# A change to a kernel

A Trainium2 kernel in raw Bass. Each change is traced through the code before it is run; then its result is given, and at the end why.

## The inputs

From the reference program:

~~~python
kernel_name = 'mk_gnn_ffn_d2_gnn_r16_0528b3'
~~~

The reference program's inputs, by name, type and shape:

~~~text
x: float32 [3125, 256]
src: int32 [50000]
dst: int32 [50000]
edge_type_16: int32 [50000]
edge_weight1: float32 [50000, 1]
L0_gnn_weight: float32 [16, 256, 256]
L0_ffn_gate_w: float32 [256, 16]
L0_ffn_gate_b: float32 [16]
L0_ffn_w1: float32 [16, 256, 512]
L0_ffn_w2: float32 [16, 256, 512]
L0_ffn_w3: float32 [16, 512, 256]
L1_gnn_W1: float32 [256, 256]
L1_gnn_a_src1: float32 [8, 32]
L1_gnn_a_dst1: float32 [8, 32]
L1_gnn_b1: float32 [256]
L1_gnn_W2: float32 [256, 256]
L1_gnn_a_src2: float32 [8, 32]
L1_gnn_a_dst2: float32 [8, 32]
L1_gnn_b2: float32 [256]
L1_ffn_sW1: float32 [256, 256]
L1_ffn_sb1: float32 [256]
L1_ffn_sW2: float32 [256, 128]
L1_ffn_sb2: float32 [128]
L1_ffn_sW3: float32 [128, 256]
L1_ffn_sb3: float32 [256]
L1_ffn_eW1: float32 [4, 256, 128]
L1_ffn_eb1: float32 [4, 128]
L1_ffn_eW2: float32 [4, 128, 64]
L1_ffn_eb2: float32 [4, 64]
L1_ffn_eW3: float32 [4, 64, 256]
L1_ffn_eb3: float32 [4, 256]
L1_ffn_gW: float32 [256, 4]
L1_ffn_gb: float32 [4]
~~~

## The kernel

This version passes the check below. Parts that the changes do not touch are left out, as marked.

~~~python
from contextlib import ExitStack
import concourse.bass as bass
from concourse import mybir
F32 = mybir.dt.float32
BF16 = mybir.dt.bfloat16
I32 = mybir.dt.int32
U32 = mybir.dt.uint32
ALU = mybir.AluOpType
ACT = mybir.ActivationFunctionType
AX = mybir.AxisListType.X
P = 128
N = 3125
NT = 25
NP = NT * P
E = 50000
ET = 391
S = 416
NS = NT + 1
D = 256
R = 16
BIG = 1.0e30
CH = 32
NCH = S // CH
HW = 33
MSG = 8 * HW
ROW = MSG + 8
HID = 512
MT = (2 * NP + R * (P - 1)) // P
class Engine:
    def __init__(self, sem):
        self.sem = sem
        self.n = 0
        self.ops = []
    def put(self, fn, *args, after=(), sig=True, **kw):
        if sig:
            self.n += 1
        self.ops.append((fn, args, kw, tuple(after), (self.sem, 1) if sig else None))
        return (self.sem, self.n)
    def dma(self, fn, stream, *args, after=(), **kw):
        stream.n += 16
        self.ops.append((fn, args, kw, tuple(after), (stream.sem, 16)))
        return (stream.sem, stream.n)
    def last(self):
        return (self.sem, self.n)
    def play(self, eng):
        seen = {}
        for fn, args, kw, after, inc in self.ops:
            for sem, v in after:
                if v > seen.get(id(sem), 0):
                    eng.wait_ge(sem, v)
                    seen[id(sem)] = v
            ins = fn(*args, **kw)
            if inc is not None:
                ins.then_inc(*inc)
class Stream:
    def __init__(self, sem):
        self.sem = sem
        self.n = 0
    def done(self):
        return (self.sem, self.n)
def build(nc, a, out):
    with ExitStack() as ctx:
        def sb(name, shape, dt=F32):
            return ctx.enter_context(nc.sbuf_tensor(name, shape, dt))
        def stream(name):
            return Stream(ctx.enter_context(nc.semaphore(name)))
        PE, DVE, AC, PL, SP = (Engine(ctx.enter_context(nc.semaphore("s_" + n)))
                               for n in ("pe", "dve", "act", "pool", "sp"))
        vec, act, ten, pool, sync = nc.vector, nc.scalar, nc.tensor, nc.gpsimd, nc.sync
        B = [ctx.enter_context(nc.psum_tensor(f"bank{i}", [P, 512], F32)) for i in range(8)]
        XG = nc.dram_tensor("xg", [MT * P, D], F32, kind="Internal").ap()
        YG = nc.dram_tensor("yg", [MT * P, D], F32, kind="Internal").ap()
        TR = nc.dram_tensor("tr", [NP * R, D], F32, kind="Internal").ap()
        HT = [nc.dram_tensor(f"ht{i}", [NP, ROW], F32, kind="Internal").ap() for i in range(2)]
        SE = {k: nc.dram_tensor("se_" + k, [ET, P], F32 if k == "nrm" else I32, kind="Internal").ap()
              for k in ("src", "dst", "rel", "nrm")}
        RD = nc.dram_tensor("rd", [S, P], F32, kind="Internal").ap()
        DLD = nc.dram_tensor("dld", [S, P], BF16, kind="Internal").ap()
        X = sb("X", [P, NS, D])
        XT = sb("XT", [P, 2, NP])
        ident = sb("ident", [P, P])
        iorow = sb("iorow", [P, P])
        iocol = sb("iocol", [P, 1])
        epsc = sb("epsc", [P, 1])
        ioi = sb("ioi", [P, P], I32)
        idx1T = sb("idx1T", [P, 512], I32)
        srcT = sb("srcT", [P, 512], I32)
        nrmT = sb("nrmT", [P, 512])
        dlT = sb("dlT", [P, 512])
        laT = sb("laT", [P, 512])
        doff = {m: sb(f"doff{m}", [1, S], I32) for m in (8, 48, D, MSG)}
        bns = sb("bns", [P, 4, 6])
        mv = sb("mv", [P, NT, 2])
        rstd = sb("rstd", [P, NT])
        xn = sb("xn", [P, 4, D])
        ARENA = 33500
        arena = sb("arena", [P, ARENA])
        top = [0]
        def take(n, shape=None, dt=F32):
            v = arena[:, top[0]:top[0] + n]
            top[0] += n
            assert top[0] <= ARENA, top[0]
            return v if dt == F32 else v.bitcast(dt)
        s_x = stream("d_x")
        s_x2 = stream("d_x2")
        s_out = stream("d_out")
        def everyone():
            return [q.last() for q in (PE, DVE, AC, PL, SP)]
        c0 = PL.put(pool.memset, ident[:, :], 0.0)
        c1 = PL.put(pool.affine_select, out=ident[:, :], in_=ident[:, :], compare_op=ALU.not_equal, fill=1.0,
                    base=0, pattern=[[-1, P]], channel_multiplier=1, after=[c0])
        c2 = PL.put(pool.iota, ioi[:, :], [[1, P]], base=0, channel_multiplier=0)
        k1 = DVE.put(vec.tensor_copy, iorow[:, :], ioi[:, :], after=[c2])
        c3 = PL.put(pool.iota, ioi[:, 0:1], [[0, 1]], base=0, channel_multiplier=1, after=[k1])
        k2 = DVE.put(vec.tensor_copy, iocol[:, :], ioi[:, 0:1], after=[c3])
        c4 = PL.put(pool.iota, ioi[:, 0:4], [[P, 4]], base=0, channel_multiplier=1, after=[k2])
        k3 = DVE.put(vec.memset, epsc[:, :], 1e-5)
        xz = DVE.put(vec.memset, X[:, NT - 1:NS, :], 0.0)
        const = [c1, k1, k2, k3]
        x_main = SP.dma(sync.dma_start, s_x, X[:, 0:NT - 1, :],
                        a["x"][0:(NT - 1) * P, :].rearrange("(t p) d -> p t d", p=P))
        x_tail = SP.dma(sync.dma_start, s_x2, X[0:N - (NT - 1) * P, NT - 1, :], a["x"][(NT - 1) * P:N, :], after=[xz])
        free = [None] * 8
        def fr(b):
            return [free[b]] if free[b] else []
        def transpose_into_xt(i, src, ready, reuse):
            b = 6 + i % 2
            PE.put(ten.transpose, B[b][:, 0:P], src[:, 0:P], ident[:, :], after=[ready] + fr(b) + const, sig=False)
            t = PE.put(ten.transpose, B[b][:, P:2 * P], src[:, P:2 * P], ident[:, :])
            free[b] = AC.put(act.copy, XT[:, :, i * P:(i + 1) * P], B[b][:, 0:2 * P].rearrange("p (k c) -> p k c", k=2),
                             after=[t] + reuse)
            return t, free[b]
        xn_free = [None] * 4
        def layernorm(after, keep=None):
            reuse = [PE.last()]
            ag = None
            bs = [None] * 4
            for i in range(NT):
                st = DVE.put(vec.bn_stats, bns[:, i % 4, :], X[:, i, :], after=after + [t for t in [bs[i % 4]] if t])
                ag = bs[i % 4] = DVE.put(vec.bn_aggr, mv[:, i, :], bns[:, i % 4, :], after=[st])
            sq = AC.put(act.activation, rstd[:, :], mv[:, :, 1], ACT.Sqrt, bias=epsc[:, 0:1], after=[ag] + const)
            rc = DVE.put(vec.reciprocal, rstd[:, :], rstd[:, :], after=[sq])
            done = None
            for i in range(NT):
                w = [t for t in [xn_free[i % 4]] if t and keep is None]
                dst = xn[:, i % 4, :] if keep is None else keep[:, i, :]
                n = DVE.put(vec.tensor_scalar, dst, X[:, i, :], mv[:, i, 0:1], rstd[:, i:i + 1],
                            ALU.subtract, ALU.mult, after=[rc] + w)
                tp, done = transpose_into_xt(i, dst, n, reuse)
                if keep is None:
                    xn_free[i % 4] = tp
            return done
# ... lines 153 to 216 left out
        mm = None
# ... lines 218 to 226 left out
        free[0] = ct
# ... lines 228 to 235 left out
        free[1] = u
# ... lines 237 to 258 left out
        for g in range(4):
            q3 = DVE.put(vec.tensor_scalar, dl[:, g, :], rows["dst"][:, g, :], d128[:, g:g + 1], None, ALU.subtract,
                         after=[d_ok])
        q4 = DVE.put(vec.tensor_copy, dlb, dl, after=[q3])
        DVE.put(vec.memset, ne[:, :, 0:1], 1.0)
        DVE.put(vec.memset, ne[:, :, P:P + 1], 1.0)
        q5 = DVE.put(vec.tensor_tensor, ne[:, :, 1:P], dl[:, :, 1:P], dl[:, :, 0:P - 1], ALU.not_equal)
        q6 = DVE.put(vec.tensor_scalar, rr, ne[:, :, 0:P], -BIG, None, ALU.mult, after=[q5])
        tabs = [(i1, idx1T, q1), (sf, srcT, q2), (rows["nrm"], nrmT, got), (dl, dlT, q3), (ne[:, :, 1:P + 1], laT, q5)]
        tab = {}
        for n, (src, dst, ok) in enumerate(tabs):
            b = 2 + n % 4
            for g in range(4):
                mm = PE.put(ten.transpose, B[b][:, g * P:(g + 1) * P], src[:, g, :], ident[:, :],
                            after=[ok] + fr(b) + const)
            tab[n] = free[b] = DVE.put(vec.tensor_copy, dst[:, :], B[b][:, :], after=[mm])
        s_dl = stream("d_dl")
        for src, dst, ok in ((rr, RD, q6), (dlb, DLD, q4)):
            SP.dma(sync.dma_start, s_dl, dst[0:3 * P, :].rearrange("(g p) c -> p g c", p=P), src[:, 0:3, :], after=[ok])
            SP.dma(sync.dma_start, s_dl, dst[3 * P:S, :], src[0:S - 3 * P, 3, :])
        steps_ok = s_dl.done()
        def reg_bank(eng, name):
            return [[eng.alloc_register(f"{name}{k}_{i}") for i in range(16)] for k in range(2)]
        class Offsets:
            def __init__(self, queue, eng, mult, most):
                self.q, self.eng, self.mult, self.most = queue, eng, mult, most
            def load(self, s0, after=()):
                bank = regs[self.q][(s0 // 16) % 2]
                self.q.put(self.eng.load, bank, doff[self.mult][0:1, s0:s0 + 16], sig=False, after=after)
            def at(self, s):
                r = regs[self.q][(s // 16) % 2][s % 16]
                return self.eng.snap(r, min_val=0, max_val=self.most)
        regs = {DVE: reg_bank(vec, "rv"), PE: reg_bank(ten, "rp")}
        NG = 8
        Gr = take(NG * D).rearrange("p (n d) -> p n d", n=NG)
        OHr = take(NG * P).rearrange("p (n d) -> p n d", n=NG)
        s_g = [stream(f"d_g{i}") for i in range(NG)]
        xf = X[:, :, :].rearrange("p t d -> p (t d)")
        xo = Offsets(DVE, vec, D, (NS - 1) * D)
        mmt = [None] * NG
        gts = {}
        addt = [None] * 8
        last_add = [DVE.last()]
        ready = [tab[0], tab[2], tab[3]] + tr_done
        def add_x(s, bank):
            def go():
                o = xf[:, bass.ds(xo.at(s), D)]
                return vec.tensor_tensor(o, o, bank[:, 0:D], ALU.add)
            return go
        LAG = 3
        for s in range(S + LAG):
            if s < S:
                n = s % NG
                w = [mmt[n]] if mmt[n] else []
                g = PL.dma(pool.indirect_dma_start, s_g[n], Gr[:, n, :], None, TR,
                           bass.IndirectOffsetOnAxis(ap=idx1T[:, s:s + 1], axis=0), after=ready + w)
                oh = DVE.put(vec.tensor_scalar, OHr[:, n, :], iorow[:, :], dlT[:, s:s + 1], nrmT[:, s:s + 1],
                             ALU.is_equal, ALU.mult, after=w + [tab[2], tab[3]])
                mmt[n] = PE.put(ten.matmul, B[n][:, 0:D], OHr[:, n, :], Gr[:, n, :], start=True, stop=True,
                                after=[g, oh] + fr(n))
                gts[s] = mmt[n]
            if s >= LAG:
                q = s - LAG
                if q % 16 == 0:
                    xo.load(q, after=[offs])
                n = q % NG
                last_add[0] = free[n] = DVE.put(add_x(q, B[n]), after=[gts[q], last_add[0]])
        x1 = last_add[0]
        quiet = everyone() + [x1]
        top[0] = base0
        XN = take(NT * D).rearrange("p (t d) -> p t d", t=NT)
# ... lines 330 to 346 left out
        A_ = take(NT * R)
# ... lines 348 to 360 left out
        NW = 3
# ... lines 362 to 369 left out
        YB = [take(2 * D).rearrange("p (k d) -> p k d", k=2) for _ in range(4)]
# ... lines 371 to 383 left out
        free[0] = v
        def softmax(x, w, tmp, after):
            v = DVE.put(vec.tensor_reduce, tmp[:, :, 0], x, AX, ALU.max, after=after)
            v = DVE.put(vec.tensor_tensor, x, x, tmp[:, :, 0:1].to_broadcast([P, NT, w]), ALU.subtract, after=[v])
            v = AC.put(act.activation, x, x, ACT.Exp, after=[v])
            v = DVE.put(vec.tensor_reduce, tmp[:, :, 0], x, AX, ALU.add, after=[v])
            v = DVE.put(vec.reciprocal, tmp[:, :, 1], tmp[:, :, 0], after=[v])
            return DVE.put(vec.tensor_tensor, x, x, tmp[:, :, 1:2].to_broadcast([P, NT, w]), ALU.mult, after=[v])
        def top2(x, after):
            v = None
            for i in range(NT):
                v = DVE.put(vec.max, m8[:, i, :], x[:, i, :], after=after)
            for i in range(NT):
                v = DVE.put(vec.max_index, i8[:, i, :], m8[:, i, :], x[:, i, :], after=[v])
            return DVE.put(vec.tensor_copy, i8f, i8, after=[v])
        def spread(w, wide, dst, tmp, after):
            io = iorow[:, 0:wide].rearrange("p (o r) -> p o r", o=1).to_broadcast([P, NT, wide])
            u = []
            for j, o in enumerate((dst, tmp)):
                v = DVE.put(vec.tensor_tensor, o, io, i8f[:, :, j:j + 1].to_broadcast([P, NT, wide]), ALU.is_equal, after=after)
                u.append(DVE.put(vec.tensor_tensor, o, o, w[:, :, j:j + 1].to_broadcast([P, NT, wide]), ALU.mult, after=[v]))
            return DVE.put(vec.tensor_tensor, dst, dst, tmp, ALU.add, after=u)
# ... lines 406 to 420 left out
        free[2] = v
# ... lines 422 to 429 left out
        v2 = DVE.put(vec.tensor_tensor, inc, inc, totT, ALU.subtract, after=[v])
# ... lines 431 to 434 left out
        free[1] = v
# ... lines 436 to 457 left out
        def weights(j, n, dst):
            def go():
                e = sync.snap(rsp[(j // 16) % 2][j % 16], min_val=0, max_val=R - 1)
                return sync.dma_start(dst.rearrange("p (o k) h -> p o k h", o=1), wv[n][:, bass.ds(e, 1), :, :])
            return go
        w_free = [None] * NW
        g_free = [None] * NW
        ew, xg = {}, {}
        def opt(t):
            return [t] if t else []
        def load_tile(j):
            b = j % NW
            if j % 16 == 0:
                SP.put(sync.load, rsp[(j // 16) % 2], eji[0:1, j:j + 16], sig=False, after=[ej_ok])
            for n, W in enumerate((W1, W2, W3)):
                ew[j] = SP.dma(weights(j, n, W[b]), s_ew[b], after=opt(w_free[b]) + [ej_ok] + quiet)
        def load_rows(j):
            b = j % NW
            xg[j] = SP.dma(sync.dma_start, s_xg[b], XGt[b], XG[j * P:(j + 1) * P, :], after=[sc] + opt(g_free[b]))
# ... lines 477 to 482 left out
        def turn(j):
            b, c = j % NW, j % 2
            for k in range(2):
                t = PE.put(ten.transpose, B[6 + c][:, k * P:(k + 1) * P], XGt[b][:, k * P:(k + 1) * P], ident[:, :],
                           after=[xg[j]] + fr(6 + c))
            g_free[b] = t
            xt_ok[j] = free[6 + c] = AC.put(act.copy, xTt[c], B[6 + c][:, 0:2 * P].rearrange("p (k c) -> p k c", k=2),
                                            after=[t] + opt(xt_free[c]) + quiet)
            if j + NW < MT:
                load_rows(j + NW)
        def up(j):
            b, c = j % NW, j % 2
            for bank, W in ((c, W1), (2 + c, W2)):
                for h in range(4):
                    for k in range(2):
                        mm = PE.put(ten.matmul, B[bank][:, h * P:(h + 1) * P], W[b][:, k, h * P:(h + 1) * P], xTt[c][:, k, :],
                                    start=(k == 0), stop=(k == 1), after=[ew[j], xt_ok[j]] + fr(bank), sig=(h == 3 and k == 1))
                if bank == c:
                    sl = free[bank] = AC.put(act.activation, sil[c], B[bank][:, :], ACT.Silu, after=[mm] + opt(sil_free[c]) + quiet)
            xt_free[c] = mm
            hid_ok[j] = free[2 + c] = sil_free[c] = DVE.put(vec.tensor_tensor, hid[c], sil[c], B[2 + c][:, :], ALU.mult,
                                                            after=[mm, sl] + opt(hid_free[c]))
        def down(j):
            b, c = j % NW, j % 2
            for h in range(4):
                mm = PE.put(ten.matmul, B[4 + c][:, 0:D], hid[c][:, h * P:(h + 1) * P], W3[b][:, h, :],
                            start=(h == 0), stop=(h == 3), after=[hid_ok[j]] + fr(4 + c), sig=(h == 3))
            hid_free[c] = w_free[b] = mm
            y = free[4 + c] = DVE.put(vec.tensor_copy, yst[c], B[4 + c][:, 0:D], after=[mm] + opt(y_free[c]))
            y_free[c] = AC.dma(act.dma_start, s_yg[c], YG[j * P:(j + 1) * P, :], yst[c], after=[y])
            if j + NW < MT:
                load_tile(j + NW)
# ... lines 515 to 521 left out
        down(MT - 1)
        s_yb = [stream(f"d_yb{i}") for i in range(4)]
        yb_free = [None] * 4
        for i in range(NT):
            b = i % 4
            for k in range(2):
                g = PL.dma(pool.indirect_dma_start, s_yb[b], YB[b][:, k, :], None, YG,
                           bass.IndirectOffsetOnAxis(ap=posi[:, k, i:i + 1], axis=0),
                           after=y_free + opt(yb_free[b]) + [pos_ok] + quiet)
            v = DVE.put(vec.scalar_tensor_tensor, X[:, i, :], YB[b][:, 0, :], m8[:, i, 0:1], X[:, i, :], ALU.mult, ALU.add,
                        after=[g, gate])
            v = yb_free[b] = DVE.put(vec.scalar_tensor_tensor, X[:, i, :], YB[b][:, 1, :], m8[:, i, 1:2], X[:, i, :],
                                     ALU.mult, ALU.add, after=[v])
        xt = layernorm([DVE.last()])
        top[0] = base0
        rep = take(2 * NCH * P).rearrange("p (g c) -> p g c", c=P)
        ACC = take(NS * MSG)
        acc3 = ACC.rearrange("p (n c) -> p n c", c=HW)
        wx = take(2 * 272).rearrange("p (k c) -> p k c", k=2)
        bb = take(D)
        tad = take(NS * 8)
        M = take(NS * 8)
        Mo = take(NS * 8)
        ln_ = take(NS * 8)
        lo_ = take(NS * 8)
        ft = take(NS * 8)
        TB = take(NS * 24, dt=BF16)
        TB3 = TB.rearrange("p (n c) -> p n c", c=48)
        tmid = take(NS * 8)
        G = [take(CH * ROW).rearrange("p (s c) -> p s c", c=ROW) for _ in range(2)]
        OH = XT[:, 0:2, :].rearrange("p k n -> p (k n)")[:, 0:CH * P].rearrange("p (s c) -> p s c", c=P)
        OT = XT[:, 0:2, :].rearrange("p k n -> p (k n)")[:, CH * P:CH * P + CH * P // 2].bitcast(BF16)
        g1 = G[1].rearrange("p s c -> p (s c)")
        hst = g1[:, 0:4 * ROW].rearrange("p (b c) -> p b c", b=4)
        avb = g1[:, 4 * ROW:4 * ROW + 2 * D].rearrange("p (s c) -> p s c", s=2)
        wtmp = g1[:, 4 * ROW + 2 * D:4 * ROW + 3 * D]
        AS = take(256).rearrange("p (g c) -> p g c", g=2)
        SC = take(256).rearrange("p (g c) -> p g c", g=2)
        SM = take(CH * 9).rearrange("p (s c) -> p s c", c=9)
        VV = take(CH * 8).rearrange("p (s c) -> p s c", c=8)
        vp = take(CH)
        EE = take(CH * 8).rearrange("p (s c) -> p s c", c=8)
        LL = take(CH * 8).rearrange("p (s c) -> p s c", c=8)
        EX = take(CH * 8).rearrange("p (s c) -> p s c", c=8)
        O = G[0].rearrange("p s c -> p (s c)")[:, 0:5 * D].rearrange("p (t c) -> p t c", c=D)
        O2 = G[0].rearrange("p s c -> p (s c)")[:, 5 * D:10 * D].rearrange("p (t c) -> p t c", c=D)
        s_rep = stream("d_rep")
        s_gat = [stream(f"d_gat{i}") for i in range(2)]
        s_ot = stream("d_ot")
        s_ht = [stream(f"d_ht{i}") for i in range(4)]
        s_gp = stream("d_gp")
        quiet = everyone() + [xt]
        rep_in = None
        for g in range(2 * NCH):
            rep_in = SP.dma(sync.dma_start, s_rep, rep[:, g, :],
                            RD[g * 16:(g + 1) * 16, :].rearrange("s (o c) -> s o c", o=1).to_broadcast([16, 8, P]),
                            after=quiet + [steps_ok])
        mo_ = Offsets(DVE, vec, 8, (NS - 1) * 8)
        ao_ = Offsets(DVE, vec, MSG, (NS - 1) * MSG)
        to_ = Offsets(PE, ten, 48, (NS - 1) * 48)
        def max_m(s, j):
            def go():
                o = M[:, bass.ds(mo_.at(s), 8)]
                return vec.tensor_tensor(o, o, VV[:, j, :], ALU.max)
            return go
        def add_acc(s, bank):
            def go():
                o = ACC[:, bass.ds(ao_.at(s), MSG)]
                return vec.tensor_tensor(o, o, bank[:, 0:MSG], ALU.add)
            return go
        def expand(s, j, b, k):
            def go():
                t = TB[:, bass.ds(to_.at(s), 48)][:, 16 * k:16 * k + 16]
                return ten.matmul(B[5][:, 16 * j:16 * j + 16], OT[:, j * P:(j + 1) * P], t,
                                  start=(k == 0), stop=(k == 2))
            return go
        def leaky(dst, src, after):
            return DVE.put(vec.scalar_tensor_tensor, dst, src, 0.2, src, ALU.mult, ALU.max, after=after)
        def gat(layer, xt, quiet):
            W, asrc, adst, bias = (a[f"L1_gnn_{n}{layer + 1}"] for n in ("W", "a_src", "a_dst", "b"))
            SP.dma(sync.dma_start, s_gp, wx[:, :, 0:D], W.rearrange("(k p) c -> p k c", p=P), after=quiet)
            for n, v in enumerate((asrc, adst)):
                SP.dma(sync.dma_start, s_gp, avb[:, n, :],
                       v.rearrange("h c -> (h c)").rearrange("(o c) -> o c", o=1).to_broadcast([P, D]))
            SP.dma(sync.dma_start, s_gp, bb, bias.rearrange("(o c) -> o c", o=1).to_broadcast([P, D]))
            p_in = s_gp.done()
            v = None
            for k in range(2):
                for n in range(2):
                    v = DVE.put(vec.tensor_tensor, wtmp, wx[:, k, 0:D], avb[:, n, :], ALU.mult,
                                after=[p_in] + ([v] if v else quiet))
                    v = DVE.put(vec.tensor_reduce, wx[:, k, D + 8 * n:D + 8 * n + 8],
                                wtmp.rearrange("p (h c) -> p h c", h=8), AX, ALU.add, after=[v])
            wx_ok = v
            z1 = DVE.put(vec.memset, tad[:, NT * 8:NS * 8], 0.0, after=quiet)
            z2 = DVE.put(vec.memset, hst, 1.0, after=quiet)
            DVE.put(vec.memset, ACC, 0.0)
            minit = DVE.put(vec.memset, M, -BIG)
            hfree = [None] * 4
            ad_ok = None
            for i in range(NT):
                b = i % 4
                for k in range(2):
                    mm = PE.put(ten.matmul, B[b][:, 0:272], XT[:, k, i * P:(i + 1) * P], wx[:, k, :],
                                start=(k == 0), stop=(k == 1), after=[xt, wx_ok] + fr(b), sig=(k == 1))
                w = [t for t in [hfree[b]] if t]
                AC.put(act.copy, hst[:, b, 0:MSG].rearrange("p (h c) -> p h c", c=HW)[:, :, 0:32],
                       B[b][:, 0:D].rearrange("p (h c) -> p h c", c=32), after=[mm, z2] + w)
                cp = AC.put(act.copy, hst[:, b, MSG:ROW], B[b][:, D:D + 8])
                ad_ok = free[b] = AC.put(act.copy, tad[:, i * 8:(i + 1) * 8], B[b][:, D + 8:D + 16], after=[z1])
                hfree[b] = SP.dma(sync.dma_start, s_ht[b], HT[layer][i * P:(i + 1) * P, :], hst[:, b, :], after=[cp])
            ht_ok = [s.done() for s in s_ht]
            ad3 = tad.rearrange("p (n h) -> p n h", h=8)
            def split(src, c, after):
                s3 = src.rearrange("p (n h) -> p n h", h=8)
                m3 = tmid.rearrange("p (n h) -> p n h", h=8)
                v = DVE.put(vec.tensor_copy, TB3[:, :, c:c + 8], s3, after=after)
                v = DVE.put(vec.tensor_tensor, m3, s3, TB3[:, :, c:c + 8], ALU.subtract, after=[v])
                v = DVE.put(vec.tensor_copy, TB3[:, :, c + 16:c + 24], m3, after=[v])
                v = DVE.put(vec.tensor_tensor, m3, m3, TB3[:, :, c + 16:c + 24], ALU.subtract, after=[v])
                return DVE.put(vec.tensor_copy, TB3[:, :, c + 32:c + 40], m3, after=[v])
            sp_ad = split(tad, 0, [ad_ok])
            use = [None, None]
            oh_free = None
            ot_free = None
            exp_last = None
            for c in range(NCH):
                b = c % 2
                w = [use[b]] if use[b] else quiet
                for j in range(CH):
                    s = c * CH + j
                    g_in = PL.dma(pool.indirect_dma_start, s_gat[b], G[b][:, j, :], None, HT[layer],
                                  bass.IndirectOffsetOnAxis(ap=srcT[:, s:s + 1], axis=0), after=ht_ok + w)
                w = [ot_free] if ot_free else ht_ok
                ot_in = SP.dma(sync.dma_start, s_ot, OT,
                               DLD[c * CH:(c + 1) * CH, :].rearrange("s c -> (s c)").rearrange("(o n) -> o n", o=1)
                               .to_broadcast([P, CH * P]), after=w)
                ot = DVE.put(vec.tensor_scalar, OT, OT, iocol[:, 0:1], None, ALU.is_equal, after=[ot_in])
                oh = DVE.put(vec.tensor_tensor, OH,
                             dlT[:, c * CH:(c + 1) * CH].rearrange("p (s o) -> p s o", o=1).to_broadcast([P, CH, P]),
                             iorow[:, :].rearrange("p (o c) -> p o c", o=1).to_broadcast([P, CH, P]), ALU.is_equal,
                             after=([oh_free] if oh_free else ht_ok))
                cp = DVE.put(vec.tensor_copy, AS.rearrange("p g (s h) -> p (g s) h", h=8), G[b][:, :, MSG:ROW], after=[g_in])
                sms = None
                scs = []
                for g in range(2):
                    tp = PE.put(ten.transpose, B[4][:, g * P:(g + 1) * P], AS[:, g, :], ident[:, :], after=[cp] + fr(4))
                for g in range(2):
                    scs.append(DVE.put(vec.tensor_tensor_scan, SC[:, g, :], rep[:, 2 * c + g, :], B[4][:, g * P:(g + 1) * P],
                                       -BIG, ALU.add, ALU.max, after=[tp, rep_in]))
                for g in range(2):
                    tp = PE.put(ten.transpose, B[7][:, g * P:(g + 1) * P], SC[:, g, :], ident[:, :], after=scs + fr(7))
                la = laT[:, c * CH:(c + 1) * CH].rearrange("p (s o) -> p s o", o=1)
                sm1 = DVE.put(vec.tensor_tensor, SM[:, :, 0:8], B[7][:, 0:256].rearrange("p (s h) -> p s h", h=8),
                              la.to_broadcast([P, CH, 8]), ALU.mult, after=[tp])
                free[4], free[7] = scs[1], sm1
                sm2 = DVE.put(vec.tensor_copy, SM[:, :, 8:9], la)
                for j in range(CH):
                    mm = PE.put(ten.matmul, B[6][:, 9 * j:9 * j + 9], OH[:, j, :], SM[:, j, :], start=True, stop=True,
                                after=[oh, sm1, sm2] + fr(6), sig=(j == CH - 1))
                pm = B[6][:, 0:9 * CH].rearrange("p (s c) -> p s c", c=9)
                v = DVE.put(vec.tensor_scalar, vp, pm[:, :, 8], -1.0, BIG, ALU.add, ALU.mult, after=[mm])
                vv = free[6] = DVE.put(vec.tensor_tensor, VV, pm[:, :, 0:8],
                                       vp.rearrange("p (s o) -> p s o", o=1).to_broadcast([P, CH, 8]), ALU.add, after=[v])
                mx = DVE.put(vec.tensor_copy, Mo, M, after=[minit])
                mx = vv if vv[1] > mx[1] else mx
                for j in range(CH):
                    s = c * CH + j
                    if s % 16 == 0:
                        mo_.load(s)
                    mx = DVE.put(max_m(s, j), after=[mx])
                v = DVE.put(vec.tensor_tensor, lo_, Mo, tad, ALU.add, after=[mx, sp_ad])
                v1 = leaky(lo_, lo_, [v])
                v = DVE.put(vec.tensor_tensor, ln_, M, tad, ALU.add, after=[mx] + ([exp_last] if exp_last else []))
                v2 = leaky(ln_, ln_, [v])
                v = DVE.put(vec.tensor_tensor, ft, lo_, ln_, ALU.subtract, after=[v1, v2])
                fx = AC.put(act.activation, ft, ft, ACT.Exp, after=[v])
                sp = split(ln_, 8, [v2] + ([exp_last] if exp_last else []))
                for j in range(CH):
                    s = c * CH + j
                    if s % 16 == 0:
                        to_.load(s)
                    for k in range(3):
                        mm = PE.put(expand(s, j, b, k), after=[sp, ot] + fr(5), sig=(j == CH - 1 and k == 2))
                exp_last = ot_free = mm
                pe = B[5][:, :].rearrange("p (s c) -> p s c", c=16)
                rs = DVE.put(vec.tensor_tensor, acc3, acc3,
                             ft.rearrange("p (n o) -> p n o", o=1).to_broadcast([P, NS * 8, HW]), ALU.mult,
                             after=[fx, DVE.last()])
                v = DVE.put(vec.tensor_tensor, EE, G[b][:, :, MSG:ROW], pe[:, :, 0:8], ALU.add, after=[mm])
                v = leaky(LL, EE, [v])
                v = DVE.put(vec.tensor_tensor, EE, LL, pe[:, :, 8:16], ALU.subtract, after=[v])
                free[5] = v
                v = DVE.put(vec.tensor_scalar, EE, EE, 0.0, None, ALU.min, after=[v])
                ex = AC.put(act.activation, EX, EE, ACT.Exp, after=[v])
                gm = G[b][:, :, 0:MSG].rearrange("p s (h c) -> p s h c", c=HW)
                ms = DVE.put(vec.tensor_tensor, gm, gm, EX.rearrange("p s (h o) -> p s h o", o=1).to_broadcast([P, CH, 8, HW]),
                             ALU.mult, after=[ex])
                ad = rs
                for j in range(CH):
                    s = c * CH + j
                    n = j % 4
                    mm = PE.put(ten.matmul, B[n][:, 0:MSG], OH[:, j, :], G[b][:, j, 0:MSG], start=True, stop=True,
                                after=[ms] + fr(n))
                    if s % 16 == 0:
                        ao_.load(s)
                    ad = free[n] = DVE.put(add_acc(s, B[n]), after=[mm, ad])
                use[b] = oh_free = mm
            return ad
        def heads(t0, t1, dst, after):
            k = t1 - t0
            num = acc3[:, t0 * 8:t1 * 8, 0:32]
            v = DVE.put(vec.tensor_tensor, dst.rearrange("p t (h c) -> p (t h) c", c=32), num,
                        ft[:, t0 * 8:t1 * 8].rearrange("p (n o) -> p n o", o=1).to_broadcast([P, 8 * k, 32]), ALU.mult,
                        after=after)
            return DVE.put(vec.tensor_tensor, dst, dst, bb.rearrange("p (o c) -> p o c", o=1).to_broadcast([P, k, D]),
                           ALU.add, after=[v])
        def denominators(after):
            v = DVE.put(vec.tensor_scalar, ft, acc3[:, :, 32], 1e-16, None, ALU.add, after=after)
            return DVE.put(vec.reciprocal, ft, ft, after=[v])
        ad = gat(0, xt, quiet)
        den = denominators([ad])
        v = PE.last()
        for t0 in range(0, NT, 5):
            v = heads(t0, t0 + 5, O, [den, v])
            v1 = DVE.put(vec.tensor_scalar, O2, O, 0.0, None, ALU.min, after=[v])
            v1 = AC.put(act.activation, O2, O2, ACT.Exp, after=[v1])
            v = DVE.put(vec.scalar_tensor_tensor, O, O, 0.0, O2, ALU.max, ALU.add, after=[v1])
            v = DVE.put(vec.tensor_scalar, O, O, -1.0, None, ALU.add, after=[v])
            for i in range(t0, t0 + 5):
                tp, xt = transpose_into_xt(i, O[:, i - t0, :], v, [])
            v = tp
        ad = gat(1, xt, everyone() + [xt])
        den = denominators([ad])
        v = DVE.last()
        for t0 in range(0, NT, 5):
            v = heads(t0, t0 + 5, O, [den, v])
            v = DVE.put(vec.tensor_tensor, X[:, t0:t0 + 5, :], X[:, t0:t0 + 5, :], O, ALU.add, after=[v])
        xt = layernorm([v])
        quiet = everyone() + [xt]
        top[0] = base0
        s_fw = stream("d_fw")
        def load(view, src, **kw):
            return SP.dma(sync.dma_start, s_fw, view, src, after=quiet, **kw)
        sW1 = take(2 * D).rearrange("p (k c) -> p k c", k=2)
# ... lines 767 to 830 left out
        for tc in range(7):
            n0 = tc * 512
            nn = min(512, NP - n0)
            hb = tc % 2
            def layer(dst, parts, lhs, rhs, bias, after, width=P):
                nonlocal nb
                b = nb % 4
                nb += 1
                for k in range(parts):
                    mm = PE.put(ten.matmul, B[b][0:width, 0:nn], lhs(k), rhs(k), start=(k == 0), stop=(k == parts - 1),
                                after=[w_in] + after + fr(b), sig=(k == parts - 1))
                free[b] = AC.put(act.activation, dst, B[b][0:width, 0:nn], ACT.Relu, bias=bias, after=[mm])
                return mm, free[b]
            def xr(k):
                return XT[:, k, n0:n0 + nn]
# ... lines 846 to 882 left out
        def _(eng):
            SP.play(eng)
            eng.wait_ge(s_out.sem, s_out.n)
        @block.gpsimd
        def _(eng):
            PL.play(eng)
        @block.scalar
        def _(eng):
            AC.play(eng)
        @block.tensor
        def _(eng):
            PE.play(eng)
        @block.vector
        def _(eng):
            DVE.play(eng)
_INS = ['x', 'src', 'dst', 'edge_type_16', 'edge_weight1', 'L0_gnn_weight', 'L0_ffn_gate_w', 'L0_ffn_gate_b',
# ... lines 899 to 902 left out
def kernel(**inputs):
# ... lines 904 to 908 left out
    for name in _INS:
        v = _np.ascontiguousarray(inputs[name])
        arrays[f"in_{name}_dram"] = v
        aps[name] = nc.dram_tensor(f"in_{name}_dram", v.shape, mybir.dt.from_np(v.dtype), kind="ExternalInput").ap()
    out = nc.dram_tensor("out_0_dram", (N, D), F32, kind="ExternalOutput").ap()
# ... lines 914 to 917 left out
~~~

## The check

Each version is built for the chip and then run in the instruction-level simulator with its race detector on. The run must end, and the outputs must be finite and agree with the reference within bounds. A version can fail by a data race, a semaphore race, a deadlock, NaN or inf, wrong values, a read of memory that it has not written, or a refusal by the build. The simulator fills memory that was never written with NaN and refuses most reads of bytes that still belong to an earlier tile.

## Change 1, to the kernel above

~~~diff
--- before.py
+++ after.py
@@ -93,7 +93,7 @@
         mv = sb("mv", [P, NT, 2])
         rstd = sb("rstd", [P, NT])
         xn = sb("xn", [P, 4, D])
-        ARENA = 33500
+        ARENA = 34300
         arena = sb("arena", [P, ARENA])
         top = [0]
         def take(n, shape=None, dt=F32):
@@ -283,12 +283,12 @@
             def __init__(self, queue, eng, mult, most):
                 self.q, self.eng, self.mult, self.most = queue, eng, mult, most
             def load(self, s0, after=()):
-                bank = regs[self.q][(s0 // 16) % 2]
+                bank = regs[self.q, self.mult == 8][(s0 // 16) % 2]
                 self.q.put(self.eng.load, bank, doff[self.mult][0:1, s0:s0 + 16], sig=False, after=after)
             def at(self, s):
-                r = regs[self.q][(s // 16) % 2][s % 16]
+                r = regs[self.q, self.mult == 8][(s // 16) % 2][s % 16]
                 return self.eng.snap(r, min_val=0, max_val=self.most)
-        regs = {DVE: reg_bank(vec, "rv"), PE: reg_bank(ten, "rp")}
+        regs = {(DVE, False): reg_bank(vec, "rv"), (DVE, True): reg_bank(vec, "rm"), (PE, False): reg_bank(ten, "rp")}
         NG = 8
         Gr = take(NG * D).rearrange("p (n d) -> p n d", n=NG)
         OHr = take(NG * P).rearrange("p (n d) -> p n d", n=NG)
@@ -534,22 +534,24 @@
                                      ALU.mult, ALU.add, after=[v])
         xt = layernorm([DVE.last()])
         top[0] = base0
-        rep = take(2 * NCH * P).rearrange("p (g c) -> p g c", c=P)
+        rep = [take(2 * P).rearrange("p (g c) -> p g c", c=P) for _ in range(2)]
         ACC = take(NS * MSG)
         acc3 = ACC.rearrange("p (n c) -> p n c", c=HW)
         wx = take(2 * 272).rearrange("p (k c) -> p k c", k=2)
         bb = take(D)
         tad = take(NS * 8)
         M = take(NS * 8)
-        Mo = take(NS * 8)
         ln_ = take(NS * 8)
-        lo_ = take(NS * 8)
+        Mo = take(8)
+        lo_ = take(8)
+        fc = take(8)
         ft = take(NS * 8)
         TB = take(NS * 24, dt=BF16)
         TB3 = TB.rearrange("p (n c) -> p n c", c=48)
         tmid = take(NS * 8)
         G = [take(CH * ROW).rearrange("p (s c) -> p s c", c=ROW) for _ in range(2)]
-        OH = XT[:, 0:2, :].rearrange("p k n -> p (k n)")[:, 0:CH * P].rearrange("p (s c) -> p s c", c=P)
+        OH = [XT[:, 0:2, :].rearrange("p k n -> p (k n)")[:, 0:CH * P].rearrange("p (s c) -> p s c", c=P),
+              take(CH * P).rearrange("p (s c) -> p s c", c=P)]
         OT = XT[:, 0:2, :].rearrange("p k n -> p (k n)")[:, CH * P:CH * P + CH * P // 2].bitcast(BF16)
         g1 = G[1].rearrange("p s c -> p (s c)")
         hst = g1[:, 0:4 * ROW].rearrange("p (b c) -> p b c", b=4)
@@ -565,20 +567,26 @@
         EX = take(CH * 8).rearrange("p (s c) -> p s c", c=8)
         O = G[0].rearrange("p s c -> p (s c)")[:, 0:5 * D].rearrange("p (t c) -> p t c", c=D)
         O2 = G[0].rearrange("p s c -> p (s c)")[:, 5 * D:10 * D].rearrange("p (t c) -> p t c", c=D)
-        s_rep = stream("d_rep")
+        s_rep = [stream(f"d_rep{i}") for i in range(2)]
         s_gat = [stream(f"d_gat{i}") for i in range(2)]
         s_ot = stream("d_ot")
         s_ht = [stream(f"d_ht{i}") for i in range(4)]
         s_gp = stream("d_gp")
         quiet = everyone() + [xt]
-        rep_in = None
-        for g in range(2 * NCH):
-            rep_in = SP.dma(sync.dma_start, s_rep, rep[:, g, :],
-                            RD[g * 16:(g + 1) * 16, :].rearrange("s (o c) -> s o c", o=1).to_broadcast([16, 8, P]),
-                            after=quiet + [steps_ok])
         mo_ = Offsets(DVE, vec, 8, (NS - 1) * 8)
         ao_ = Offsets(DVE, vec, MSG, (NS - 1) * MSG)
         to_ = Offsets(PE, ten, 48, (NS - 1) * 48)
+        def keep_m(s):
+            return lambda: vec.tensor_copy(Mo, M[:, bass.ds(mo_.at(s), 8)])
+        def old_m(s):
+            return lambda: vec.tensor_tensor(lo_, Mo, tad[:, bass.ds(mo_.at(s), 8)], ALU.add)
+        def drop_m(s):
+            return lambda: vec.tensor_tensor(fc, lo_, ln_[:, bass.ds(mo_.at(s), 8)], ALU.subtract)
+        def rescale(s):
+            def go():
+                o = ACC[:, bass.ds(ao_.at(s), MSG)].rearrange("p (h c) -> p h c", c=HW)
+                return vec.tensor_tensor(o, o, fc.rearrange("p (h o) -> p h o", o=1).to_broadcast([P, 8, HW]), ALU.mult)
+            return go
         def max_m(s, j):
             def go():
                 o = M[:, bass.ds(mo_.at(s), 8)]
@@ -589,7 +597,7 @@
                 o = ACC[:, bass.ds(ao_.at(s), MSG)]
                 return vec.tensor_tensor(o, o, bank[:, 0:MSG], ALU.add)
             return go
-        def expand(s, j, b, k):
+        def expand(s, j, k):
             def go():
                 t = TB[:, bass.ds(to_.at(s), 48)][:, 16 * k:16 * k + 16]
                 return ten.matmul(B[5][:, 16 * j:16 * j + 16], OT[:, j * P:(j + 1) * P], t,
@@ -642,92 +650,147 @@
                 return DVE.put(vec.tensor_copy, TB3[:, :, c + 32:c + 40], m3, after=[v])
             sp_ad = split(tad, 0, [ad_ok])
             use = [None, None]
-            oh_free = None
-            ot_free = None
-            exp_last = None
-            for c in range(NCH):
+            ot_free = [None]
+            rep_free = [None, None]
+            g_in, ot_in, rep_in, oh_ok, ot_ok = {}, {}, {}, {}, {}
+            tok = {}
+            last_max = [minit]
+            last_add = [minit]
+            def fetch(c):
                 b = c % 2
-                w = [use[b]] if use[b] else quiet
+                w = opt(use[b]) + ht_ok + quiet
                 for j in range(CH):
                     s = c * CH + j
-                    g_in = PL.dma(pool.indirect_dma_start, s_gat[b], G[b][:, j, :], None, HT[layer],
-                                  bass.IndirectOffsetOnAxis(ap=srcT[:, s:s + 1], axis=0), after=ht_ok + w)
-                w = [ot_free] if ot_free else ht_ok
-                ot_in = SP.dma(sync.dma_start, s_ot, OT,
-                               DLD[c * CH:(c + 1) * CH, :].rearrange("s c -> (s c)").rearrange("(o n) -> o n", o=1)
-                               .to_broadcast([P, CH * P]), after=w)
-                ot = DVE.put(vec.tensor_scalar, OT, OT, iocol[:, 0:1], None, ALU.is_equal, after=[ot_in])
-                oh = DVE.put(vec.tensor_tensor, OH,
-                             dlT[:, c * CH:(c + 1) * CH].rearrange("p (s o) -> p s o", o=1).to_broadcast([P, CH, P]),
-                             iorow[:, :].rearrange("p (o c) -> p o c", o=1).to_broadcast([P, CH, P]), ALU.is_equal,
-                             after=([oh_free] if oh_free else ht_ok))
-                cp = DVE.put(vec.tensor_copy, AS.rearrange("p g (s h) -> p (g s) h", h=8), G[b][:, :, MSG:ROW], after=[g_in])
-                sms = None
-                scs = []
+                    g_in[c] = PL.dma(pool.indirect_dma_start, s_gat[b], G[b][:, j, :], None, HT[layer],
+                                     bass.IndirectOffsetOnAxis(ap=srcT[:, s:s + 1], axis=0), after=w)
                 for g in range(2):
-                    tp = PE.put(ten.transpose, B[4][:, g * P:(g + 1) * P], AS[:, g, :], ident[:, :], after=[cp] + fr(4))
+                    rep_in[c] = SP.dma(sync.dma_start, s_rep[b], rep[b][:, g, :],
+                                       RD[c * CH + g * 16:c * CH + (g + 1) * 16, :].rearrange("s (o c) -> s o c", o=1)
+                                       .to_broadcast([16, 8, P]), after=opt(rep_free[b]) + quiet + [steps_ok])
+                ot_in[c] = SP.dma(sync.dma_start, s_ot, OT,
+                                  DLD[c * CH:(c + 1) * CH, :].rearrange("s c -> (s c)").rearrange("(o n) -> o n", o=1)
+                                  .to_broadcast([P, CH * P]), after=opt(ot_free[0]) + ht_ok)
+            def masks(c):
+                b = c % 2
+                ot_ok[c] = DVE.put(vec.tensor_scalar, OT, OT, iocol[:, 0:1], None, ALU.is_equal, after=[ot_in[c]])
+                oh_ok[c] = DVE.put(vec.tensor_tensor, OH[b],
+                                   dlT[:, c * CH:(c + 1) * CH].rearrange("p (s o) -> p s o", o=1).to_broadcast([P, CH, P]),
+                                   iorow[:, :].rearrange("p (o c) -> p o c", o=1).to_broadcast([P, CH, P]), ALU.is_equal,
+                                   after=opt(use[b]) + ht_ok)
+                cp = DVE.put(vec.tensor_copy, AS.rearrange("p g (s h) -> p (g s) h", h=8), G[b][:, :, MSG:ROW], after=[g_in[c]])
                 for g in range(2):
-                    scs.append(DVE.put(vec.tensor_tensor_scan, SC[:, g, :], rep[:, 2 * c + g, :], B[4][:, g * P:(g + 1) * P],
-                                       -BIG, ALU.add, ALU.max, after=[tp, rep_in]))
+                    tok["t"] = PE.put(ten.transpose, B[4][:, g * P:(g + 1) * P], AS[:, g, :], ident[:, :], after=[cp] + fr(4))
+            def scans(c):
+                b = c % 2
+                sc = []
                 for g in range(2):
-                    tp = PE.put(ten.transpose, B[7][:, g * P:(g + 1) * P], SC[:, g, :], ident[:, :], after=scs + fr(7))
+                    sc.append(DVE.put(vec.tensor_tensor_scan, SC[:, g, :], rep[b][:, g, :], B[4][:, g * P:(g + 1) * P],
+                                      -BIG, ALU.add, ALU.max, after=[tok["t"], rep_in[c]]))
+                free[4] = rep_free[b] = sc[1]
+                for g in range(2):
+                    tok["b"] = PE.put(ten.transpose, B[7][:, g * P:(g + 1) * P], SC[:, g, :], ident[:, :], after=sc + fr(7))
+            def ends(c):
+                b = c % 2
                 la = laT[:, c * CH:(c + 1) * CH].rearrange("p (s o) -> p s o", o=1)
-                sm1 = DVE.put(vec.tensor_tensor, SM[:, :, 0:8], B[7][:, 0:256].rearrange("p (s h) -> p s h", h=8),
-                              la.to_broadcast([P, CH, 8]), ALU.mult, after=[tp])
-                free[4], free[7] = scs[1], sm1
-                sm2 = DVE.put(vec.tensor_copy, SM[:, :, 8:9], la)
+                s2 = DVE.put(vec.tensor_copy, SM[:, :, 8:9], la)
+                s1 = free[7] = DVE.put(vec.tensor_tensor, SM[:, :, 0:8], B[7][:, 0:256].rearrange("p (s h) -> p s h", h=8),
+                                       la.to_broadcast([P, CH, 8]), ALU.mult, after=[tok["b"]])
                 for j in range(CH):
-                    mm = PE.put(ten.matmul, B[6][:, 9 * j:9 * j + 9], OH[:, j, :], SM[:, j, :], start=True, stop=True,
-                                after=[oh, sm1, sm2] + fr(6), sig=(j == CH - 1))
+                    tok["m"] = PE.put(ten.matmul, B[6][:, 9 * j:9 * j + 9], OH[b][:, j, :], SM[:, j, :], start=True, stop=True,
+                                      after=[oh_ok[c], s1, s2] + fr(6), sig=(j == CH - 1))
+            def values(c):
                 pm = B[6][:, 0:9 * CH].rearrange("p (s c) -> p s c", c=9)
-                v = DVE.put(vec.tensor_scalar, vp, pm[:, :, 8], -1.0, BIG, ALU.add, ALU.mult, after=[mm])
-                vv = free[6] = DVE.put(vec.tensor_tensor, VV, pm[:, :, 0:8],
-                                       vp.rearrange("p (s o) -> p s o", o=1).to_broadcast([P, CH, 8]), ALU.add, after=[v])
-                mx = DVE.put(vec.tensor_copy, Mo, M, after=[minit])
-                mx = vv if vv[1] > mx[1] else mx
-                for j in range(CH):
-                    s = c * CH + j
-                    if s % 16 == 0:
-                        mo_.load(s)
-                    mx = DVE.put(max_m(s, j), after=[mx])
-                v = DVE.put(vec.tensor_tensor, lo_, Mo, tad, ALU.add, after=[mx, sp_ad])
-                v1 = leaky(lo_, lo_, [v])
-                v = DVE.put(vec.tensor_tensor, ln_, M, tad, ALU.add, after=[mx] + ([exp_last] if exp_last else []))
+                v = DVE.put(vec.tensor_scalar, vp, pm[:, :, 8], -1.0, BIG, ALU.add, ALU.mult, after=[tok["m"]])
+                free[6] = DVE.put(vec.tensor_tensor, VV, pm[:, :, 0:8],
+                                  vp.rearrange("p (s o) -> p s o", o=1).to_broadcast([P, CH, 8]), ALU.add, after=[v])
+                mo_.load(c * CH)
+                DVE.put(keep_m(c * CH), after=[last_max[0]])
+                last_max[0] = DVE.last()
+            def maximum(c, j):
+                s = c * CH + j
+                if s % 16 == 0 and j:
+                    mo_.load(s)
+                last_max[0] = DVE.put(max_m(s, j), after=[last_max[0]])
+            def tables(c):
+                v = DVE.put(vec.tensor_tensor, ln_, M, tad, ALU.add, after=[last_max[0], sp_ad])
                 v2 = leaky(ln_, ln_, [v])
-                v = DVE.put(vec.tensor_tensor, ft, lo_, ln_, ALU.subtract, after=[v1, v2])
-                fx = AC.put(act.activation, ft, ft, ACT.Exp, after=[v])
-                sp = split(ln_, 8, [v2] + ([exp_last] if exp_last else []))
+                sp = split(ln_, 8, [v2])
                 for j in range(CH):
                     s = c * CH + j
                     if s % 16 == 0:
                         to_.load(s)
                     for k in range(3):
-                        mm = PE.put(expand(s, j, b, k), after=[sp, ot] + fr(5), sig=(j == CH - 1 and k == 2))
-                exp_last = ot_free = mm
+                        tok["e"] = PE.put(expand(s, j, k), after=[sp, ot_ok[c]] + fr(5), sig=(j == CH - 1 and k == 2))
+                ot_free[0] = tok["e"]
+                if c:
+                    mo_.load(c * CH)
+                    v = DVE.put(old_m(c * CH), after=[sp])
+                    v = leaky(lo_, lo_, [v])
+                    v = DVE.put(drop_m(c * CH), after=[v])
+                    tok["f"] = AC.put(act.activation, fc, fc, ACT.Exp, after=[v])
+            def weights_of(c):
+                b = c % 2
+                ao_.load(c * CH)
                 pe = B[5][:, :].rearrange("p (s c) -> p s c", c=16)
-                rs = DVE.put(vec.tensor_tensor, acc3, acc3,
-                             ft.rearrange("p (n o) -> p n o", o=1).to_broadcast([P, NS * 8, HW]), ALU.mult,
-                             after=[fx, DVE.last()])
-                v = DVE.put(vec.tensor_tensor, EE, G[b][:, :, MSG:ROW], pe[:, :, 0:8], ALU.add, after=[mm])
+                v = DVE.put(vec.tensor_tensor, EE, G[b][:, :, MSG:ROW], pe[:, :, 0:8], ALU.add, after=[tok["e"]])
                 v = leaky(LL, EE, [v])
-                v = DVE.put(vec.tensor_tensor, EE, LL, pe[:, :, 8:16], ALU.subtract, after=[v])
-                free[5] = v
+                v = free[5] = DVE.put(vec.tensor_tensor, EE, LL, pe[:, :, 8:16], ALU.subtract, after=[v])
                 v = DVE.put(vec.tensor_scalar, EE, EE, 0.0, None, ALU.min, after=[v])
-                ex = AC.put(act.activation, EX, EE, ACT.Exp, after=[v])
-                gm = G[b][:, :, 0:MSG].rearrange("p s (h c) -> p s h c", c=HW)
-                ms = DVE.put(vec.tensor_tensor, gm, gm, EX.rearrange("p s (h o) -> p s h o", o=1).to_broadcast([P, CH, 8, HW]),
-                             ALU.mult, after=[ex])
-                ad = rs
-                for j in range(CH):
+                tok["x"] = AC.put(act.activation, EX, EE, ACT.Exp, after=[v])
+                if c:
+                    last_add[0] = DVE.put(rescale(c * CH), after=[tok["f"], last_add[0]])
+            def weigh(c):
+                b = c % 2
+                tok["w"] = []
+                for q in range(0, CH, 8):
+                    gm = G[b][:, q:q + 8, 0:MSG].rearrange("p s (h c) -> p s h c", c=HW)
+                    ex = EX[:, q:q + 8, :].rearrange("p s (h o) -> p s h o", o=1).to_broadcast([P, 8, 8, HW])
+                    tok["w"].append(DVE.put(vec.tensor_tensor, gm, gm, ex, ALU.mult, after=[tok["x"]]))
+            def sums(c, j0, j1):
+                b = c % 2
+                for j in range(j0, j1):
                     s = c * CH + j
                     n = j % 4
-                    mm = PE.put(ten.matmul, B[n][:, 0:MSG], OH[:, j, :], G[b][:, j, 0:MSG], start=True, stop=True,
-                                after=[ms] + fr(n))
-                    if s % 16 == 0:
+                    mm = PE.put(ten.matmul, B[n][:, 0:MSG], OH[b][:, j, :], G[b][:, j, 0:MSG], start=True, stop=True,
+                                after=[tok["w"][j // 8], oh_ok[c]] + fr(n))
+                    if s % 16 == 0 and j:
                         ao_.load(s)
-                    ad = free[n] = DVE.put(add_acc(s, B[n]), after=[mm, ad])
-                use[b] = oh_free = mm
-            return ad
+                    last_add[0] = free[n] = DVE.put(add_acc(s, B[n]), after=[mm, last_add[0]])
+                use[b] = PE.last()
+            fetch(0)
+            masks(0)
+            scans(0)
+            ends(0)
+            values(0)
+            for j in range(CH):
+                maximum(0, j)
+            tables(0)
+            fetch(1)
+            weights_of(0)
+            weigh(0)
+            for c in range(NCH):
+                n = c + 1
+                if n == NCH:
+                    sums(c, 0, CH)
+                    break
+                masks(n)
+                sums(c, 0, 4)
+                scans(n)
+                sums(c, 4, 8)
+                ends(n)
+                sums(c, 8, 12)
+                values(n)
+                for j in range(CH):
+                    maximum(n, j)
+                    if j % 2 == 1:
+                        sums(c, 12 + j // 2, 13 + j // 2)
+                tables(n)
+                sums(c, 28, CH)
+                if n + 1 < NCH:
+                    fetch(n + 1)
+                weights_of(n)
+                weigh(n)
+            return last_add[0]
         def heads(t0, t1, dst, after):
             k = t1 - t0
             num = acc3[:, t0 * 8:t1 * 8, 0:32]
~~~

### Trace

1. The hunks in order.
 - ARENA grows from 33500 to 34300.
 - `regs` is keyed by (queue, `mult == 8`), and a DVE bank pair "rm" is added.
 - `rep` shrinks to two [P,2,P] buffers. `Mo` and `lo_` shrink to 8 columns, `fc` is new, and OH becomes two buffers (XT and arena).
 - `s_rep` becomes two streams, and the 26 up-front `rep` loads go.
 - `keep_m`, `old_m`, `drop_m` and `rescale` are new, and `expand` loses `b`.
 - The chunk loop becomes `fetch`, `masks`, `scans`, `ends`, `values`, `maximum`, `tables`, `weights_of`, `weigh` and `sums`, with chunk n=c+1 prepared among the sums of chunk c.

2. SBUF space. In bytes per partition: X 26624, XT 25600, ident+iorow+ioi 1536, iocol+epsc 8, five 512-column tables 10240, doff 6656, bns+mv+rstd 396, xn 4096, arena 137200. The sum is 212356 against about 208 KiB (about 212,800), so a few hundred bytes remain. The printed tensors fit; an `sb` in left-out lines would count too.

3. Arena sum for the GAT stage, in words. New: rep 512, ACC 6864, wx 544, bb 256, tad/M/ln_/ft 832, Mo/lo_/fc 24, TB 624, tmid 208, G 17408, OH[1] 4096, AS+SC 512, SM 288, VV 256, vp 32, EE/LL/EX 768, in all 33224. Old was 32336. `base0` is in left-out lines; the old assert gives base0 ≤ 1164 and the new one needs ≤ 1076. Only that narrow band fails.

4. Are registers mixed up? c*CH/16 = 2c is even, so `weights_of(c)` loads rv bank 0 and `sums` at j=16 loads bank 1. `weights_of(n)` reloads bank 0 after `sums(c, 28, CH)`, which uses bank 1. For the maxima, `values` loads rm bank 0, j=16 loads rm bank 1, and `tables` reloads bank 0 before `old_m` and `drop_m`. The rm/rv split is what lets the two interleave. DVE now names 64 registers; the Trainium skill does not give the limit, so a build risk stays.

5. Is rescaling one tile enough? The old code multiplied all of ACC by exp(old−new), which is 1 for tiles whose M did not move. S = 391+25 fits steps that advance edge tile or node tile, with several consecutive steps per tile. In chunk n, only the tile of step n*CH can then hold earlier sums. Others have ACC zero, where a factor changes nothing. The code that fills doff is left out, but this ordering matches the constants. For a fresh first tile, Mo=-BIG gives fc=exp(about −2e29)=0, times ACC 0. For a padding tile both sides are equal and fc is 1. No NaN arises. c=0 skips it, as ACC is zero.

6. Is Mo taken at the right time? `values(n)` runs `keep_m` after `last_max[0]`, the last maximum of chunk c, and before the maxima of n. Sums of c still running use EX made against that same M. `rescale(n)` waits `[tok["f"], last_add[0]]` and is put after `sums(c, 28, CH)`. The next add waits on it. Scales agree.

7. Same-engine reads after writes. The DRAIN is no fence by the Trainium skill's VectorE page, so each chain needs a wait. `keep_m` signals after VV, and the first maximum waits on `DVE.last()`, which covers both. `old_m` waits sp, later than keep. leaky waits it; `drop_m` waits leaky, also later than ln_; Exp waits drop. `ln_` waits the last maximum and sp_ad. All close by counter order.

8. G buffers. `fetch(n+1)` writes G[c%2] after `use[b]`, set to `PE.last()` by `sums(c, 28, CH)`: the 32nd matmul, which waits tok["w"][3] and hence all DVE work on G. fetch(1) writes over hst, avb and wtmp; it waits `ht_ok` and `quiet`, and HT stores follow cp, the matmul and wx_ok. `masks(1)` waits g_in[1]. For c=12 no fetch follows, and heads waits `PE.last()` before overwriting G[0].

9. OH and OT. OH[0] lies in XT; its first write waits ht_ok, past all XT matmuls. OH[1] is wholly written by masks(1) before `ends(1)`. masks(2) waits use[0], the sums of chunk 0. Single OT: `fetch(n+1)` waits ot_free from `tables(n)`, its last reader. DLD readiness is not named on that DMA, but the SP queue already waited steps_ok for the rep DMA ahead of it in the same fetch.

10. rep. RD[c*32+g*16 ...] equals the old row (2c+g)*16. Reload waits rep_free[b], the scan of chunk c−2. The two DMAs share a stream, and the reader waits the total: 32 at chunk 0, 64 at chunk 2. The next pair is issued only after that wait, so early increments cannot satisfy it; s_gat and s_ot behave alike.

11. Dropped waits: does split still wait for TB's readers? `exp_last` is gone, but `weights_of(n-1)` on DVE waited tok["e"] before `tables(n)`. AS is overwritten in masks(n) after scans(n−1) waited tok["t"]. SC is overwritten after ends waited tok["b"], and SM after values waited tok["m"]. EE and EX are reused after weigh waited tok["x"]. fc is rewritten by DVE after its own rescale, and ACT waits DVE.

12. PSUM banks. Bank 4: transposes wait free[4]=sc[1]. Bank 7: free[7]=s1. Bank 6: free[6]=VV. Bank 5: free[5] follows the last pe read. Banks 0–3: each matmul waits free[j%4], the add four steps back, or ACT's last HT copy at first. Different engines never meet in one bank unordered. Every matmul starts its own region, and the three-part expand group is not interrupted in bank 5.

13. Deadlock? Every token waited on was made earlier in Python order, and queues play in that order. The wait graph is acyclic. Sums run 0–3, 4–7, 8–11, then j//2 adds 12–27, then 28–31: each once.

14. Operands and layer 2. `rescale` views 264 columns as [P,8,33] with fc broadcast, all in SBUF on DVE; its dynamic slice has the form of add_acc. State lists are recreated in each gat call, and quiet=`everyone()` covers rep, G and ACC. ft is no longer written in gat, but denominators writes it whole before reading. XT rewrites after gat 0 wait a PE transpose behind all OH/OT readers.

15. Weighing: no race or wrong value was found. What remains is build risk, from 64 DVE registers and the unseen base0 and sb lines. The riskiest new access is rescale of ACC amid the pipelined sums, closed by `after=[tok["f"], last_add[0]]`. The forecast is a pass.

Verdict before the run: it passes the check (chance of passing: 82 in 100).

### Result

The version passed the check.

## Why change 1 passed

A near version failed with a data race:

~~~text
RaceCondition: Single-core race (core 0)
WRITE(XT) without proper synchronization with prior op WRITE(XT) that updates d_ot to 16, but this WRITE only waited on d_ot >= 0. Both are SDMA packets (numbered per (queue, engine) ring, over the whole run, in the order their producers registered them): prior is packets on HWDGE queue of SP (qSPDynamicHW) engines 0,1,2,3,4,5,6,7,8,9,10,11,12,13,14,15 (#331 on engine 0); current is packets on HWDGE queue of SP (qSPDynamicHW) engines 0,1,2,3,4,5,6,7,8,9,10,11,12,13,14,15 (#334 on engine 0): same ring (engine 0), but no packet from #331 up to (not including) #334 carries DMB or WB, and a bit on [cut]
[cut]
~~~

From that version to this one:

~~~diff
--- before.py
+++ after.py
@@ -763,8 +763,8 @@
             ends(0)
             values(0)
-            fetch(1)
             for j in range(CH):
                 maximum(0, j)
             tables(0)
+            fetch(1)
             weights_of(0)
             weigh(0)
~~~

The place most easily broken is the single OT buffer, which lies in XT. `fetch(c)` fills it by a DMA with `after=opt(ot_free[0]) + ht_ok`. `ot_free` starts as `[None]`, and `opt` drops a None. It is assigned only in `tables`, and `put` and `dma` store the waits when the line is traced, so `fetch(1)` is protected only if `tables(0)` comes before it.

Here it does. `ot_free[0] = tok["e"]` makes the second OT DMA wait for chunk 0's last expand matmul. That matmul waited on `ot_ok[0]`, whose instruction waited on `ot_in[0]`, d_ot at 16. The write is thus ordered after the first DMA, the in-place compare and the PE readers.

The near version put `fetch(1)` before the maxima and `tables(0)`, so only `ht_ok` remained. The message fits: WRITE(XT) after the WRITE(XT) that takes d_ot to 16, with a wait of "d_ot >= 0". It names the two DMA writes. By the code, the compare and the expand reads of chunk 0 lost their protection too, which the message does not name.

The Trainium skill's DMA page gives the deciding rule: two DMAs on the same queue or engine are not ordered where the later one reads or writes bytes that the earlier one writes, and a wait on the first one's full completion semaphore orders them. The message agrees. The chip was not run.

The trace in hindsight. The forecast was right. Step 9 decided it, "`fetch(n+1)` waits ot_free from `tables(n)`", with step 10 carrying it to s_ot. At n=0 this holds only because `fetch(1)` stands below `tables(0)`, a placement the trace never singled out; step 15 ranked `rescale` as riskiest instead.

Step 12 has one false phrase, "Every matmul starts its own region": `expand` passes `start=(k == 0)`, so one of each three does. Step 8's "heads waits `PE.last()`" is true only after the first `gat` call. After the second, `v = DVE.last()`, and the matmuls are covered because the last add, which `den` and `v` follow, waited on the last of them.

The sums of 212356 bytes and 33224 words recount correctly. Steps 3 and 5 rested on left-out lines, `base0` and the filling of `doff`. The pass settles that the arena, the other `sb` tensors and the 64 DVE registers were accepted, and that rescaling one tile stays within the check.

To carry over. When a loop is split into helpers that read a "free" token from mutable state, check for each peeled call that reuses a buffer an earlier call has used, such as `fetch(1)` with OT, that the line assigning the token is traced before it. For a single buffer that compute engines read between two fills by DMA, having both DMAs on one queue does not replace that wait.
